# A change to a kernel

A Trainium2 kernel in raw Bass. Each change is traced through the code before it is run; then its result is given, and at the end why.

## The inputs

From the reference program:

~~~python
kernel_name = 'mk_metaformer_d1_conv_nhwc128_r4_08b6ea'
~~~

The reference program's inputs, by name, type and shape:

~~~text
x: float32 [1, 128, 128, 32]
L0_conv_Z_mask_row: float32 [1, 128, 128]
L0_conv_ln1_w: float32 [32]
L0_conv_ln1_b: float32 [32]
L0_conv_lrp_w: float32 [64, 32]
L0_conv_lrp_b: float32 [64]
L0_conv_gate_w: float32 [64, 32]
L0_conv_gate_b: float32 [64]
L0_conv_og_w: float32 [32, 32]
L0_conv_og_b: float32 [32]
L0_conv_ln2_w: float32 [32]
L0_conv_ln2_b: float32 [32]
L0_conv_op_w: float32 [32, 32]
L0_conv_out_bias: float32 [32]
L0_ffn_router_w: float32 [32, 8]
L0_ffn_router_b: float32 [8]
L0_ffn_expert_w: float32 [8, 32, 32]
L0_ffn_expert_b: float32 [8, 32]
~~~

## The kernel

This version passes the check below. Parts that the changes do not touch are left out, as marked.

~~~python
from contextlib import ExitStack
import concourse.bass as bass
from concourse import mybir
P = 128
N = 128
C = 32
E = 8
R = P // C
F1 = 4 * C
G = 8
JG = N // G
W = JG * C
CH = JG // R
PARTS = 3
KW = R * PARTS * E
LN_C_EPS = 1e-6
LN_EPS = 1e-5
ALU = mybir.AluOpType
ACT = mybir.ActivationFunctionType
F32 = mybir.dt.float32
BF16 = mybir.dt.bfloat16
AX_X = mybir.AxisListType.X
EARLY = [("w1", R * F1), ("b1", R * F1), ("ln1_w", 1), ("ln1_b", 1), ("centre", P), ("mean", P), ("ident", P),
         ("mask", N)]
LATE = [("w4", R * 2 * C), ("router", R * E), ("expert", 2 * C), ("expert_b", 2 * C), ("ln2_w", 1), ("ln2_b", 1),
        ("og_b", R * C), ("out_b", C), ("router_b", E), ("part", PARTS), ("sel", 2 * R * P), ("prio", E)]
def columns(parts):
    at, out = 0, {}
    for name, width in parts:
        out[name] = (at, width)
        at += width
    return out, at
def bass_metaformer(nc, x_k, x_i, early, late, out):
    ecol, EW = columns(EARLY)
    lcol, LW = columns(LATE)
    with ExitStack() as ctx:
        def sb(name, width, dt=F32):
            return ctx.enter_context(nc.sbuf_tensor(name, [P, width], dt))
        def sem(name):
            return ctx.enter_context(nc.semaphore(name))
        def grid(ap, inner=C):
            return ap.rearrange("p (j c) -> p j c", c=inner)
        ps = ctx.enter_context(nc.psum_tensor("ps", [P, 8, 512], F32))
        xk = sb("xk", N * C)
# ... lines 45 to 49 left out
        x1F = lr[:, 0:N * C]
        x1c = lr[:, N * C:2 * N * C]
        early_sb = sb("early_sb", EW)
# ... lines 53 to 55 left out
        gates = sb("gates", 4 * W)
        sq = sb("sq", 2 * W)
        stats = sb("stats", 4 * N)
        nmean, ssum, std, rstd = (stats[:, n * N:(n + 1) * N] for n in range(4))
        ones_b = sb("ones_b", P, BF16)
        ones_f = sb("ones_f", P)
        lnb = sb("lnb", P)
        w1in = sb("w1in", R * F1)
        wexp = sb("wexp", 2 * C)
        w1 = sb("w1m", R * F1)
# ... lines 66 to 74 left out
        logit = sb("logit", N * E)
        tk = [sb(f"tk{n}", N * E) for n in range(3)]
        pair = sb("pair", 4 * N)
        w3 = sb("w3", N * PARTS * E, BF16)
        w3F = sb("w3F", N * N // R, BF16)
        xrep = sb("xrep", R * W)
        def ecp(name):
            a, w = ecol[name]
            return early_sb[:, a:a + w]
        def lcp(name):
            a, w = lcol[name]
            return late_sb[:, a:a + w]
# ... lines 87 to 89 left out
        s_early = sem("early_loaded")
# ... lines 91 to 93 left out
        s_ones = sem("ones_ready")
        s_dve = sem("dve_step")
        s_mean = sem("mean_ready")
        s_sum = sem("sum_ready")
        s_cent = sem("centred")
        s_sq = sem("squares_ready")
        s_var = sem("variance_ready")
        s_std = sem("std_ready")
        s_lnb = sem("shift_ready")
# ... lines 103 to 122 left out
        s_gs = sem("out_gate_ready")
        s_u1 = sem("update_scaled")
# ... lines 125 to 128 left out
        s_f5 = sem("x1F_ready")
        s_c5 = sem("x1_centred")
        s_q5 = sem("x1_squares_ready")
        s_l5 = sem("logits_ready")
        s_v5 = sem("x1_sums_ready")
        s_norm = sem("logits_scaled")
        s_logit = sem("router_logits_ready")
        s_cand = sem("candidates_marked")
        s_rank = sem("candidates_ranked")
        s_rem = sem("remainder_ready")
        s_part = sem("part_ready")
        s_wt = sem("weights_transposed")
        s_wf = sem("w3F_ready")
        s_xh = sem("xhat_ready")
# ... lines 143 to 149 left out
        s_o = sem("result_T_ready")
        s_out = [sem(f"out_stored{n}") for n in range(2)]
        s_rstd = sem("rstd_ready")
        s_diff = sem("logit_difference_ready")
        s_prob = sem("probabilities_ready")
        block = ctx.enter_context(nc.Block())
        SPREAD = [2, 3, 6, 7]
        def prod(slot, n):
            return (tri, triF)[slot][:, n * W:(n + 1) * W]
        def xhat4(slot):
            return xi[:, slot * R * W:(slot + 1) * R * W]
        def w3part(n, part):
            return w3[:, :].rearrange("p (h j n e) -> p h j n e", h=2, n=PARTS, e=E)[:, n, :, part, :]
        yF = sq
        ident_b = sb("ident_b", P, BF16)
        def wait(eng, semaphore, value):
            if not isinstance(value, int) or value > 0:
                eng.wait_ge(semaphore, value)
        def groups(eng, body):
            body(0, 0)
            body(1, 1)
            with eng.Fori(1, G // 2) as turn:
                body(turn * 2, 0)
                body(turn * 2 + 1, 1)
        def ahead(eng, first, then):
            first(0, 0)
            first(1, 1)
            then(0, 0)
            first(2, 0)
            then(1, 1)
            with eng.Fori(1, G // 2 - 1) as turn:
                first(turn * 2 + 1, 1)
                then(turn * 2, 0)
                first(turn * 2 + 2, 0)
                then(turn * 2 + 1, 1)
            first(G - 1, 1)
            then(G - 2, 0)
            then(G - 1, 1)
        def far_ahead(eng, first, then):
            first(0, 0)
            first(1, 1)
            for g in range(2):
                first(g + 2, g)
                then(g, g)
            with eng.Fori(1, G // 2 - 1) as turn:
                for n in range(2):
                    first(turn * 2 + (n + 2), n)
                    then(turn * 2 + n, n)
            then(G - 2, 0)
            then(G - 1, 1)
# ... lines 200 to 214 left out
            after(G - 2, 0)
            before(G - 1, 1)
            after(G - 1, 1)
        def half(slot, p):
            b = 4 * slot + 2 * p
            return ps[:, b:b + 2, :].rearrange("p b (r f) -> p (b r) f", f=F1)
        @block.sync
        def _(sp):
            sp.dma_start(early_sb[:, :], early).then_inc(s_early, 16)
            QW = N * C // 4
            for n in range(4):
                sp.dma_start(xk[:, n * QW:(n + 1) * QW], x_k[:, n * QW:(n + 1) * QW]).then_inc(s_xk[n], 16)
            sp.dma_start(late_sb[:, :], late).then_inc(s_late, 16)
            sp.dma_start(xi[:, :], x_i).then_inc(s_xi, 16)
            def store(g, slot):
                sp.wait_ge(s_o, g + 1)
                sp.dma_start(out[:, bass.ds(g * W, W)], ering[:, slot * W:(slot + 1) * W])\
                    .then_inc(s_out[slot], 16)
            groups(sp, store)
            for stored in s_out:
                sp.wait_ge(stored, 16 * G // 2)
        @block.gpsimd
        def _(pool):
            pool.memset(ones_b[:, :], 1.0).then_inc(s_ones, 1)
            pool.memset(ones_f[:, :], 1.0).then_inc(s_ones, 1)
            QJ = N // 4
            for n in range(4):
                pool.wait_ge(s_mean, n + 1)
                v = grid(xk[:, n * QJ * C:(n + 1) * QJ * C])
                m = nmean[:, n * QJ:(n + 1) * QJ].unsqueeze(2).broadcast_to([P, QJ, C])
                pool.tensor_tensor(v, v, m, ALU.add).then_inc(s_cent, 1)
            def masked(g, slot):
                for p in range(2):
                    pool.wait_ge(s_gate, 2 * g + (p + 1))
                    v = grid(gates[:, (2 * slot + p) * W:(2 * slot + p + 1) * W], 2 * C)
                    m = mask[:, bass.ds(g * JG + 8 * p, 8)].unsqueeze(2).broadcast_to([P, 8, 2 * C])
                    pool.tensor_tensor(v, v, m, ALU.mult).then_inc(s_gm, 1)
            groups(pool, masked)
            pool.wait_ge(s_xi, 16)
            pool.wait_ge(s_trs, 4)
            pool.wait_ge(s_trd, 4)
            def residual(g, slot):
                pool.tensor_tensor(xi[:, bass.ds(g * W, W)], xi[:, bass.ds(g * W, W)],
                                   tri[:, bass.ds(g * W, W)], ALU.add).then_inc(s_res, 1)
            groups(pool, residual)
            HE = N * E // 2
            def shifted(g, slot):
                pool.wait_ge(s_u1, g + 1)
                v = grid(sq[:, slot * W:(slot + 1) * W])
                pool.tensor_tensor(v, v, cb[:, :].unsqueeze(1).broadcast_to([P, JG, C]), ALU.add)\
                    .then_inc(s_u2, 1)
            groups(pool, shifted)
            pool.wait_ge(s_rstd, 1)
            pool.wait_ge(s_l5, 2 * G)
            for n in range(2):
                v = grid(logit[:, n * HE:(n + 1) * HE], E)
                pool.tensor_tensor(v, v, rstd[:, n * N // 2:(n + 1) * N // 2].unsqueeze(2)
                                   .broadcast_to([P, N // 2, E]), ALU.mult).then_inc(s_norm, 1)
            for n in range(2):
                v = grid(logit[:, n * HE:(n + 1) * HE], E)
                pool.wait_ge(s_norm, n + 1)
                pool.tensor_tensor(v, v, lcp("router_b").unsqueeze(1).broadcast_to([P, N // 2, E]),
                                   ALU.add).then_inc(s_logit, 1)
            for at in (0, 2):
                for n in range(2):
                    v = grid(tk[at][:, n * HE:(n + 1) * HE], E)
                    pool.wait_ge(s_cand, at + n + 1)
                    pool.tensor_tensor(v, v, lcp("prio").unsqueeze(1).broadcast_to([P, N // 2, E]),
                                       ALU.mult).then_inc(s_rank, 1)
            def xhat(g, slot):
                wait(pool, s_rep, 4 * g - 4)
                pool.tensor_tensor(xhat4(slot).rearrange("p (j e c) -> p j e c", e=R, c=C),
                                   grid(x1c)[:, bass.ds(g * JG, JG), :].unsqueeze(2).broadcast_to([P, JG, R, C]),
                                   rstd[:, bass.ds(g * JG, JG)].unsqueeze(2).unsqueeze(3).broadcast_to([P, JG, R, C]),
                                   ALU.mult).then_inc(s_xh, 1)
            groups(pool, xhat)
        @block.scalar
        def _(act):
            def square_quarter(n):
                act.wait_ge(s_cent, n + 1)
                act.activation(gates_q(n), xk[:, n * 1024:(n + 1) * 1024], ACT.Square).then_inc(s_sq, 1)
            def gates_q(n):
                return gates[:, (n % 2) * 1024:(n % 2 + 1) * 1024]
            for n in range(4):
                if n >= 2:
                    act.wait_ge(s_sum, n - 1)
                square_quarter(n)
            act.wait_ge(s_var, 1)
            act.activation(std, ssum, ACT.Sqrt).then_inc(s_std, 1)
            def evacuate(g, slot):
                act.wait_ge(s_tp, g + 1)
                act.activation(fring[:, slot * W:(slot + 1) * W], ps[:, 4 * slot, :], ACT.Copy, bias=1.0).then_inc(s_xT, 1)
            def gate(p):
                def body(g, slot):
                    act.wait_ge(s_proj, 2 * g + (p + 1))
                    act.activation(grid(gates[:, (2 * slot + p) * W:(2 * slot + p + 1) * W], 2 * C),
                                   half(slot, p)[:, :, 0:2 * C], ACT.Sigmoid).then_inc(s_gate, 1)
                return body
# ... lines 313 to 317 left out
            def triF_copy(g, slot):
                act.wait_ge(s_t4, g + 1)
                act.activation(triF[:, bass.ds(g * W, W)], ps[:, slot, :], ACT.Copy).then_inc(s_f4, 1)
            def square4(g, slot):
                act.wait_ge(s_c4, g + 1)
                wait(act, s_v4, g - 1)
                act.activation(gates[:, slot * W:(slot + 1) * W], ps[:, 2 + slot, :], ACT.Square).then_inc(s_q4, 1)
            ahead(act, triF_copy, square4)
            act.wait_ge(s_var, 2)
            act.activation(std, ssum, ACT.Sqrt).then_inc(s_std, 1)
            def out_gate(g, slot):
                act.wait_ge(s_go, g + 1)
                wait(act, s_u3, g - 1)
                act.activation(grid(gates[:, slot * W:(slot + 1) * W]),
                               grid(ps[:, 4 + 2 * slot, :]),
                               ACT.Sigmoid).then_inc(s_gs, 1)
            groups(act, out_gate)
            def x1F_copy(g, slot):
                act.wait_ge(s_t5, g + 1)
                act.activation(x1F[:, bass.ds(g * W, W)], ps[:, slot, :], ACT.Copy).then_inc(s_f5, 1)
            def rc(slot):
                return ps[:, 2 + 2 * slot:4 + 2 * slot, 0:2 * R * (C + E)].rearrange("p b (j f) -> p b j f", f=C + E)
            def square5(g, slot):
                act.wait_ge(s_c5, g + 1)
                act.activation(x1c[:, bass.ds(g * W, W)].rearrange("p (b j c) -> p b j c", b=2, c=C),
                               rc(slot)[:, :, :, 0:C], ACT.Copy).then_inc(s_l5, 1)
                act.activation(logit[:, bass.ds(g * JG * E, JG * E)].rearrange("p (b j c) -> p b j c", b=2, c=E),
                               rc(slot)[:, :, :, C:C + E], ACT.Copy).then_inc(s_l5, 1)
                wait(act, s_v5, g - 1)
                act.activation(gates[:, (2 + slot) * W:(3 + slot) * W].rearrange("p (b j c) -> p b j c", b=2, c=C),
                               rc(slot)[:, :, :, 0:C], ACT.Square).then_inc(s_q5, 1)
            ahead(act, x1F_copy, square5)
            act.wait_ge(s_var, 3)
            act.activation(std, ssum, ACT.Sqrt).then_inc(s_std, 1)
            for n in range(2):
                lo, hi = n * N // 2, (n + 1) * N // 2
                act.wait_ge(s_diff, n + 1)
                act.activation(pair[:, 2 * N + lo:2 * N + hi], pair[:, N + lo:N + hi], ACT.Sigmoid,
                               scale=-1.0).then_inc(s_prob, 1)
                act.activation(pair[:, 3 * N + lo:3 * N + hi], pair[:, N + lo:N + hi], ACT.Sigmoid).then_inc(s_prob, 1)
            for part in range(PARTS):
                for n in range(2):
                    act.wait_ge(s_rem, 2 * part + n + 1)
                    act.activation(w3part(n, part), grid(tk[0][:, n * N * E // 2:(n + 1) * N * E // 2], E),
                                   ACT.Copy).then_inc(s_part, 1)
            def w3F_copy(g, slot):
                act.wait_ge(s_wt, g + 1)
                act.activation(w3F[0:KW, bass.ds(g * W, W)], ps[0:KW, slot, 0:W // 2].bitcast(BF16),
                               ACT.Copy).then_inc(s_wf, 1)
            groups(act, w3F_copy)
            def replicate(g, slot):
                for r in range(R):
                    act.wait_ge(s_rep, 4 * g + (r + 1))
                    wait(act, s_pr, 8 * g + (2 * r - 6))
                    act.activation(xrep[:, r * W:(r + 1) * W], ps[:, r % 2, :], ACT.Copy, bias=1.0).then_inc(s_xr, 1)
            def result(g, slot, stored):
                act.wait_ge(s_bk, g + 1)
                wait(act, s_out[slot], 16 * stored)
                act.activation(ering[:, slot * W:(slot + 1) * W], ps[:, 4 + slot, :], ACT.Copy).then_inc(s_o, 1)
# ... lines 377 to 389 left out
        def _(pe):
# ... lines 391 to 419 left out
            def turn_tri(g):
                for q in range(CH):
                    t = pe.transpose(ps[:, g % 2, q * P:(q + 1) * P], tri[:, g * W + q * P:g * W + (q + 1) * P], ident)
                t.then_inc(s_t4, 1)
# ... lines 424 to 446 left out
            def gate_update(g):
                if g >= 2:
                    pe.wait_ge(s_gs, g - 1)
                    pe.wait_ge(s_u1, g - 1)
                for q in range(CH):
                    chunk = triF[:, g * W + q * P:g * W + (q + 1) * P]
                    cols = slice(q * P, (q + 1) * P)
                    pe.matmul(ps[:, 4 + 2 * (g % 2), cols], chunk, w4[:, 0:P], start=True, stop=False)
                    pe.matmul(ps[:, 4 + 2 * (g % 2), cols], ones_b[:, :], bias4[:, :], start=False, stop=True)
                    m = pe.matmul(ps[:, 5 + 2 * (g % 2), cols], chunk, w4[:, P:2 * P], start=True, stop=True)
                m.then_inc(s_go, 1)
            for g in range(G):
                gate_update(g)
            def turn_x1(g):
                pe.wait_ge(s_x1, g + 1)
                for q in range(CH):
                    t = pe.transpose(ps[:, g % 2, q * P:(q + 1) * P], x1[:, g * W + q * P:g * W + (q + 1) * P], ident)
                t.then_inc(s_t5, 1)
            def centre_x1(g):
                pe.wait_ge(s_f5, g + 1)
                if g >= 2:
                    pe.wait_ge(s_q5, g - 1)
                elif g == 0:
                    pe.wait_ge(s_u1, G)
                    pe.wait_ge(s_gs, G)
                    pe.wait_ge(s_q4, G)
                for q in range(CH):
                    m = pe.matmul(ps[:, 2 + 2 * (g % 2) + q // 2, (q % 2) * R * (C + E):(q % 2 + 1) * R * (C + E)],
                                  x1F[:, g * W + q * P:g * W + (q + 1) * P], rcm[:, :], start=True, stop=True)
                m.then_inc(s_c5, 1)
            turn_x1(0)
            for g in range(G):
                if g + 1 < G:
                    if g >= 1:
                        pe.wait_ge(s_f5, g)
                    turn_x1(g + 1)
                centre_x1(g)
            pe.wait_ge(s_part, 2 * PARTS)
            for g in range(G):
                if g >= 2:
                    pe.wait_ge(s_wf, g - 1)
                for q in range(CH):
                    n = g * CH + q
# ... lines 490 to 545 left out
        def _(dve):
            steps = [0]
            def link(ins):
                steps[0] += 1
                ins.then_inc(s_dve, 1)
                dve.wait_ge(s_dve, steps[0])
            def over(small, n, inner):
                return small.unsqueeze(2).broadcast_to([P, n, inner])
# ... lines 554 to 562 left out
                link(dve.tensor_copy(part, value))
                link(dve.scalar_tensor_tensor(out=to, in0=part, scalar=sel[:, 2:3], in1=other,
                                              op0=ALU.mult, op1=ALU.add))
            dve.wait_ge(s_early, 16)
            dve.wait_ge(s_ones, 2)
            link(dve.tensor_scalar(w1in[:, :], ecp("w1"), ecp("ln1_w"), None, ALU.mult))
            dve.tensor_scalar(lnb[:, :], ecp("mean"), ecp("ln1_b"), None, ALU.mult).then_inc(s_lnb, 1)
            QJ = N // 4
            for n in range(4):
                dve.wait_ge(s_xk[n], 16)
                link(dve.tensor_reduce(ssum[:, n * QJ:(n + 1) * QJ], grid(xk[:, n * QJ * C:(n + 1) * QJ * C]),
                                       AX_X, ALU.add))
                dve.tensor_scalar(nmean[:, n * QJ:(n + 1) * QJ], ssum[:, n * QJ:(n + 1) * QJ], -1.0 / C, None,
                                  ALU.mult).then_inc(s_mean, 1)
            dve.wait_ge(s_brow, 1)
            dve.scalar_tensor_tensor(out=w1[:, :], in0=ecp("b1"), scalar=1.0 / C, in1=ps[:, 7, :],
                                     op0=ALU.mult, op1=ALU.add).then_inc(s_w1, 1)
            for n in range(4):
                dve.wait_ge(s_sq, n + 1)
                link(dve.tensor_reduce(ssum[:, n * QJ:(n + 1) * QJ],
                                       grid(gates[:, (n % 2) * 1024:(n % 2 + 1) * 1024]), AX_X, ALU.add))
                dve.engine_nop().then_inc(s_sum, 1)
            def normaliser(scale, shift, turn):
                dve.tensor_scalar(ssum, ssum, scale, shift, ALU.mult, ALU.add).then_inc(s_var, 1)
                dve.wait_ge(s_std, turn)
                link(dve.reciprocal(rstd, std))
            normaliser((1.0 + LN_EPS) / C, LN_C_EPS * LN_EPS, 1)
            def scaled(g, slot):
                wait(dve, s_tp, g - 1)
                dve.tensor_tensor(grid(ering[:, slot * W:(slot + 1) * W]), grid(xk[:, :])[:, bass.ds(g * JG, JG), :],
                                  over(rstd[:, bass.ds(g * JG, JG)], JG, C), ALU.mult).then_inc(s_xs, 1)
            def gated(g, slot):
                for p in range(2):
                    dve.wait_ge(s_gm, 2 * g + (p + 1))
                    dve.tensor_tensor(lr[:, :].rearrange("p (f i) -> p i f", i=N)[:, bass.ds(g * JG + 8 * p, 8), :],
                                      half(slot, p)[:, :, 2 * C:4 * C],
                                      grid(gates[:, (2 * slot + p) * W:(2 * slot + p + 1) * W], 2 * C),
                                      ALU.mult).then_inc(s_lr, 1)
            far_ahead(dve, scaled, gated)
            dve.wait_ge(s_late, 16)
            dve.tensor_scalar(w4in[:, :], lcp("w4"), lcp("ln2_w"), None, ALU.mult)
            link(dve.tensor_scalar(lnb[:, :], ones_f[:, :], lcp("ln2_b"), None, ALU.mult))
            dve.engine_nop().then_inc(s_lnb, 1)
            link(dve.tensor_copy(split_a[:, 0:R * C], lcp("og_b")))
            split_selected(split_a[:, 0:R * C], split_b[:, 0:R * C], part_b[:, 0:R * C], bias4[:, :])
# ... lines 608 to 613 left out
            def sums(squares, done, at):
                def body(g, slot):
                    dve.wait_ge(squares, g + 1)
                    dve.tensor_reduce(ssum[:, bass.ds(g * JG, JG)], grid(gates[:, (at + slot) * W:(at + slot + 1) * W]),
                                      AX_X, ALU.add).then_inc(done, 1)
                return body
            groups(dve, sums(s_q4, s_v4, 0))
            dve.wait_ge(s_v4, G)
            dve.tensor_scalar(ssum, ssum, 1.0 / C, LN_EPS, ALU.mult, ALU.add).then_inc(s_var, 1)
            dve.wait_ge(s_brow, 5)
            link(dve.scalar_tensor_tensor(out=wexp[:, :], in0=lcp("expert_b"), scalar=1.0 / C, in1=ps[:, 7, 0:2 * C],
                                          op0=ALU.mult, op1=ALU.add))
# ... lines 626 to 628 left out
            link(dve.tensor_copy(w4[:, P:2 * P], ps[:, 5, P:2 * P]))
            link(dve.tensor_copy(rv[:, :, 0:C], centre.rearrange("p (r c) -> p r c", c=C)))
            dve.tensor_copy(rv[:, :, C:C + E], ps[:, 6, 0:R * E].rearrange("p (r e) -> p r e", e=E)).then_inc(s_w4, 1)
            dve.wait_ge(s_std, 2)
            link(dve.reciprocal(rstd, std))
            def update(g, slot):
                dve.wait_ge(s_go, g + 1)
                wait(dve, s_x1, g - 1)
                dve.tensor_tensor(grid(sq[:, slot * W:(slot + 1) * W]),
                                  grid(ps[:, 5 + 2 * slot, :]),
                                  over(rstd[:, bass.ds(g * JG, JG)], JG, C), ALU.mult).then_inc(s_u1, 1)
            def close(g, slot):
                dve.wait_ge(s_u2, g + 1)
                dve.wait_ge(s_gs, g + 1)
                v = sq[:, slot * W:(slot + 1) * W]
                dve.tensor_tensor(v, v, gates[:, slot * W:(slot + 1) * W], ALU.mult).then_inc(s_u3, 1)
                dve.wait_ge(s_res, g + 1)
                dve.wait_ge(s_u3, g + 1)
                dve.tensor_tensor(x1[:, bass.ds(g * W, W)], v, xi[:, bass.ds(g * W, W)], ALU.add).then_inc(s_x1, 1)
            ahead(dve, update, close)
            groups(dve, sums(s_q5, s_v5, 2))
            dve.wait_ge(s_v5, G)
            normaliser(1.0 / C, LN_EPS, 3)
            dve.engine_nop().then_inc(s_rstd, 1)
            HN = N // 2
            def of(tile, n, inner=E):
                return tile[:, n * HN * inner:(n + 1) * HN * inner]
            def each(tile, n):
                return grid(of(tile, n), E)
            best, gap, p1, p2 = (pair[:, n * N:(n + 1) * N] for n in range(4))
            top = ssum
            first, rest, second = tk
            def candidates(values, largest, to, n):
                link(dve.tensor_reduce(of(largest, n, 1), each(values, n), AX_X, ALU.max))
                dve.tensor_tensor(each(to, n), each(values, n), over(of(largest, n, 1), HN, E),
                                  ALU.is_equal).then_inc(s_cand, 1)
            def pick(to, n, count):
                dve.wait_ge(s_rank, count)
                link(dve.tensor_reduce(of(top, n, 1), each(to, n), AX_X, ALU.max))
                link(dve.tensor_tensor(each(to, n), each(to, n), over(of(top, n, 1), HN, E), ALU.is_equal))
            for n in range(2):
                dve.wait_ge(s_logit, n + 1)
                candidates(logit, best, first, n)
            for n in range(2):
                pick(first, n, n + 1)
                link(dve.scalar_tensor_tensor(out=of(rest, n), in0=of(first, n), scalar=-1e30, in1=of(logit, n),
                                              op0=ALU.mult, op1=ALU.add))
                candidates(rest, gap, second, n)
            for n in range(2):
                dve.wait_ge(s_cand, 3 + n)
                dve.tensor_tensor(of(gap, n, 1), of(gap, n, 1), of(best, n, 1), ALU.subtract).then_inc(s_diff, 1)
            for n in range(2):
                pick(second, n, n + 3)
            for n in range(2):
                dve.wait_ge(s_prob, 2 * n + 2)
                link(dve.tensor_tensor(each(first, n), each(first, n), over(of(p1, n, 1), HN, E), ALU.mult))
                link(dve.tensor_tensor(each(second, n), each(second, n), over(of(p2, n, 1), HN, E), ALU.mult))
                dve.tensor_tensor(of(first, n), of(first, n), of(second, n), ALU.add).then_inc(s_rem, 1)
            for part in range(PARTS - 1):
                for n in range(2):
                    dve.wait_ge(s_part, 2 * part + n + 1)
                    dve.tensor_tensor(each(first, n), each(first, n), w3part(n, part), ALU.subtract).then_inc(s_rem, 1)
            def products(g, slot):
                wait(dve, s_y, g - 1)
                for r in range(R):
                    dve.wait_ge(s_xr, 4 * g + (r + 1))
                    for h in range(2):
                        n = 2 * r + h
                        dve.wait_ge(s_wb, 8 * g + (n + 1))
                        dve.tensor_tensor(prod(slot, n), ps[:, SPREAD[n % 4], :], xrep[:, r * W:(r + 1) * W],
                                          ALU.mult).then_inc(s_pr, 1)
            def add_x1(g, slot):
                dve.wait_ge(s_y, g + 1)
                wait(dve, s_bk, g - 1)
                dve.tensor_tensor(yF[:, slot * W:(slot + 1) * W], ps[:, 4 + slot, :],
                                  x1F[:, bass.ds(g * W, W)], ALU.add).then_inc(s_yf, 1)
            ahead(dve, products, add_x1)
_OUT = ((1, N, N, C), "float32")
def kernel(**inputs):
# ... lines 708 to 713 left out
    def blocks(m):
        out = _np.zeros((R, m.shape[0], R, m.shape[1]), f32)
        for r in range(R):
            out[r, :, r, :] = m
        return out.reshape(R * m.shape[0], R * m.shape[1])
    def rows(v, times=1):
        return _np.tile(v, times)[None, :].repeat(P, axis=0)
    def column(v):
        return _np.tile(v, R)[:, None]
    ident = _np.eye(P, dtype=f32)
    centre = blocks(_np.eye(C, dtype=f32) - _np.full((C, C), 1.0 / C, f32))
    part = _np.eye(P, PARTS, dtype=f32)
# ... lines 726 to 730 left out
    prio = rows(_np.arange(E, 0, -1).astype(f32))
    fields = {
        "w1": blocks(_np.concatenate([a["gate_w"].T, a["lrp_w"].T], axis=1)),
        "b1": blocks(_np.tile(_np.concatenate([a["gate_b"], a["lrp_b"]]), (C, 1))),
# ... lines 735 to 753 left out
    args = [nc.dram_tensor(n, v.shape, _mybir.dt.from_np(v.dtype), kind="ExternalInput").ap()
            for n, v in arrays.items()]
    out = nc.dram_tensor("out_0", (N, N * C), _mybir.dt.from_np(_np.dtype(_OUT[1])), kind="ExternalOutput").ap()
# ... lines 757 to 760 left out
~~~

## The check

Each version is built for the chip and then run in the instruction-level simulator with its race detector on. The run must end, and the outputs must be finite and agree with the reference within bounds. A version can fail by a data race, a semaphore race, a deadlock, NaN or inf, wrong values, a read of memory that it has not written, or a refusal by the build. The simulator fills memory that was never written with NaN and refuses most reads of bytes that still belong to an earlier tile.

## Change 1, to the kernel above

~~~diff
--- before.py
+++ after.py
@@ -95,7 +95,7 @@
         s_dve = sem("dve_step")
         s_mean = sem("mean_ready")
         s_sum = sem("sum_ready")
-        s_cent = sem("centred")
+        s_cent = [sem(f"centred{n}") for n in range(4)]
         s_sq = sem("squares_ready")
         s_var = sem("variance_ready")
         s_std = sem("std_ready")
@@ -131,12 +131,13 @@
         s_q5 = sem("x1_squares_ready")
         s_l5 = sem("logits_ready")
         s_v5 = sem("x1_sums_ready")
-        s_norm = sem("logits_scaled")
-        s_logit = sem("router_logits_ready")
-        s_cand = sem("candidates_marked")
-        s_rank = sem("candidates_ranked")
-        s_rem = sem("remainder_ready")
-        s_part = sem("part_ready")
+        s_cand, s_rank, s_diff, s_prob, s_rem, s_part = (
+            [sem(f"{name}{n}") for n in range(2)] for name in
+            ("candidates_marked", "candidates_ranked", "logit_difference_ready", "probabilities_ready",
+             "remainder_ready", "part_ready"))
+        s_rstd1 = sem("mixer_rstd_ready")
+        s_var5 = sem("x1_variance_ready")
+        s_std5 = sem("x1_std_ready")
         s_wt = sem("weights_transposed")
         s_wf = sem("w3F_ready")
         s_xh = sem("xhat_ready")
@@ -150,8 +151,6 @@
         s_o = sem("result_T_ready")
         s_out = [sem(f"out_stored{n}") for n in range(2)]
         s_rstd = sem("rstd_ready")
-        s_diff = sem("logit_difference_ready")
-        s_prob = sem("probabilities_ready")
         block = ctx.enter_context(nc.Block())
         SPREAD = [2, 3, 6, 7]
         def prod(slot, n):
@@ -186,8 +185,6 @@
             then(G - 2, 0)
             then(G - 1, 1)
         def far_ahead(eng, first, then):
-            first(0, 0)
-            first(1, 1)
             for g in range(2):
                 first(g + 2, g)
                 then(g, g)
@@ -215,15 +212,23 @@
             after(G - 2, 0)
             before(G - 1, 1)
             after(G - 1, 1)
+        QJ = N // 4
+        HN = N // 2
+        X1_LAG = 2
+        def centre_quarter(eng, n):
+            v = grid(xk[:, n * QJ * C:(n + 1) * QJ * C])
+            m = nmean[:, n * QJ:(n + 1) * QJ].unsqueeze(2).broadcast_to([P, QJ, C])
+            return eng.tensor_tensor(v, v, m, ALU.add)
         def half(slot, p):
             b = 4 * slot + 2 * p
             return ps[:, b:b + 2, :].rearrange("p b (r f) -> p (b r) f", f=F1)
         @block.sync
         def _(sp):
-            sp.dma_start(early_sb[:, :], early).then_inc(s_early, 16)
             QW = N * C // 4
             for n in range(4):
                 sp.dma_start(xk[:, n * QW:(n + 1) * QW], x_k[:, n * QW:(n + 1) * QW]).then_inc(s_xk[n], 16)
+                if n == 1:
+                    sp.dma_start(early_sb[:, :], early).then_inc(s_early, 16)
             sp.dma_start(late_sb[:, :], late).then_inc(s_late, 16)
             sp.dma_start(xi[:, :], x_i).then_inc(s_xi, 16)
             def store(g, slot):
@@ -237,12 +242,9 @@
         def _(pool):
             pool.memset(ones_b[:, :], 1.0).then_inc(s_ones, 1)
             pool.memset(ones_f[:, :], 1.0).then_inc(s_ones, 1)
-            QJ = N // 4
-            for n in range(4):
-                pool.wait_ge(s_mean, n + 1)
-                v = grid(xk[:, n * QJ * C:(n + 1) * QJ * C])
-                m = nmean[:, n * QJ:(n + 1) * QJ].unsqueeze(2).broadcast_to([P, QJ, C])
-                pool.tensor_tensor(v, v, m, ALU.add).then_inc(s_cent, 1)
+            for n in (1, 2):
+                pool.wait_ge(s_mean, n)
+                centre_quarter(pool, n).then_inc(s_cent[n], 1)
             def masked(g, slot):
                 for p in range(2):
                     pool.wait_ge(s_gate, 2 * g + (p + 1))
@@ -257,30 +259,19 @@
                 pool.tensor_tensor(xi[:, bass.ds(g * W, W)], xi[:, bass.ds(g * W, W)],
                                    tri[:, bass.ds(g * W, W)], ALU.add).then_inc(s_res, 1)
             groups(pool, residual)
-            HE = N * E // 2
             def shifted(g, slot):
                 pool.wait_ge(s_u1, g + 1)
                 v = grid(sq[:, slot * W:(slot + 1) * W])
                 pool.tensor_tensor(v, v, cb[:, :].unsqueeze(1).broadcast_to([P, JG, C]), ALU.add)\
                     .then_inc(s_u2, 1)
             groups(pool, shifted)
-            pool.wait_ge(s_rstd, 1)
-            pool.wait_ge(s_l5, 2 * G)
             for n in range(2):
-                v = grid(logit[:, n * HE:(n + 1) * HE], E)
-                pool.tensor_tensor(v, v, rstd[:, n * N // 2:(n + 1) * N // 2].unsqueeze(2)
-                                   .broadcast_to([P, N // 2, E]), ALU.mult).then_inc(s_norm, 1)
-            for n in range(2):
-                v = grid(logit[:, n * HE:(n + 1) * HE], E)
-                pool.wait_ge(s_norm, n + 1)
-                pool.tensor_tensor(v, v, lcp("router_b").unsqueeze(1).broadcast_to([P, N // 2, E]),
-                                   ALU.add).then_inc(s_logit, 1)
-            for at in (0, 2):
-                for n in range(2):
-                    v = grid(tk[at][:, n * HE:(n + 1) * HE], E)
-                    pool.wait_ge(s_cand, at + n + 1)
-                    pool.tensor_tensor(v, v, lcp("prio").unsqueeze(1).broadcast_to([P, N // 2, E]),
-                                       ALU.mult).then_inc(s_rank, 1)
+                for at in (0, 2):
+                    v = grid(tk[at][:, n * HN * E:(n + 1) * HN * E], E)
+                    pool.wait_ge(s_cand[n], at // 2 + 1)
+                    pool.tensor_tensor(v, v, lcp("prio").unsqueeze(1).broadcast_to([P, HN, E]),
+                                       ALU.mult).then_inc(s_rank[n], 1)
+            pool.wait_ge(s_rstd, 2)
             def xhat(g, slot):
                 wait(pool, s_rep, 4 * g - 4)
                 pool.tensor_tensor(xhat4(slot).rearrange("p (j e c) -> p j e c", e=R, c=C),
@@ -291,16 +282,17 @@
         @block.scalar
         def _(act):
             def square_quarter(n):
-                act.wait_ge(s_cent, n + 1)
-                act.activation(gates_q(n), xk[:, n * 1024:(n + 1) * 1024], ACT.Square).then_inc(s_sq, 1)
-            def gates_q(n):
-                return gates[:, (n % 2) * 1024:(n % 2 + 1) * 1024]
-            for n in range(4):
-                if n >= 2:
-                    act.wait_ge(s_sum, n - 1)
-                square_quarter(n)
-            act.wait_ge(s_var, 1)
-            act.activation(std, ssum, ACT.Sqrt).then_inc(s_std, 1)
+                act.wait_ge(s_cent[n], 1)
+                wait(act, s_sum, n - 1)
+                act.activation(gates[:, (n % 2) * QJ * C:(n % 2 + 1) * QJ * C], xk[:, n * QJ * C:(n + 1) * QJ * C],
+                               ACT.Square).then_inc(s_sq, 1)
+            def root(n, ready, done, count):
+                act.wait_ge(ready, count)
+                act.activation(std[:, n * HN:(n + 1) * HN], ssum[:, n * HN:(n + 1) * HN], ACT.Sqrt).then_inc(done, 1)
+            for n in range(2):
+                square_quarter(2 * n)
+                square_quarter(2 * n + 1)
+                root(n, s_var, s_std, n + 1)
             def evacuate(g, slot):
                 act.wait_ge(s_tp, g + 1)
                 act.activation(fring[:, slot * W:(slot + 1) * W], ps[:, 4 * slot, :], ACT.Copy, bias=1.0).then_inc(s_xT, 1)
@@ -323,48 +315,63 @@
                 wait(act, s_v4, g - 1)
                 act.activation(gates[:, slot * W:(slot + 1) * W], ps[:, 2 + slot, :], ACT.Square).then_inc(s_q4, 1)
             ahead(act, triF_copy, square4)
-            act.wait_ge(s_var, 2)
-            act.activation(std, ssum, ACT.Sqrt).then_inc(s_std, 1)
+            for n in range(2):
+                root(n, s_var, s_std, 3 + n)
             def out_gate(g, slot):
                 act.wait_ge(s_go, g + 1)
                 wait(act, s_u3, g - 1)
                 act.activation(grid(gates[:, slot * W:(slot + 1) * W]),
                                grid(ps[:, 4 + 2 * slot, :]),
                                ACT.Sigmoid).then_inc(s_gs, 1)
-            groups(act, out_gate)
             def x1F_copy(g, slot):
                 act.wait_ge(s_t5, g + 1)
-                act.activation(x1F[:, bass.ds(g * W, W)], ps[:, slot, :], ACT.Copy).then_inc(s_f5, 1)
-            def rc(slot):
-                return ps[:, 2 + 2 * slot:4 + 2 * slot, 0:2 * R * (C + E)].rearrange("p b (j f) -> p b j f", f=C + E)
+                act.activation(x1F[:, g * W:(g + 1) * W], ps[:, slot, :], ACT.Copy).then_inc(s_f5, 1)
+            rc = ps[:, 2:4, 0:2 * R * (C + E)].rearrange("p b (j f) -> p b j f", f=C + E)
             def square5(g, slot):
                 act.wait_ge(s_c5, g + 1)
-                act.activation(x1c[:, bass.ds(g * W, W)].rearrange("p (b j c) -> p b j c", b=2, c=C),
-                               rc(slot)[:, :, :, 0:C], ACT.Copy).then_inc(s_l5, 1)
-                act.activation(logit[:, bass.ds(g * JG * E, JG * E)].rearrange("p (b j c) -> p b j c", b=2, c=E),
-                               rc(slot)[:, :, :, C:C + E], ACT.Copy).then_inc(s_l5, 1)
+                act.activation(x1c[:, g * W:(g + 1) * W].rearrange("p (b j c) -> p b j c", b=2, c=C),
+                               rc[:, :, :, 0:C], ACT.Copy).then_inc(s_l5, 1)
+                act.activation(logit[:, g * JG * E:(g + 1) * JG * E].rearrange("p (b j c) -> p b j c", b=2, c=E),
+                               rc[:, :, :, C:C + E], ACT.Copy).then_inc(s_l5, 1)
                 wait(act, s_v5, g - 1)
                 act.activation(gates[:, (2 + slot) * W:(3 + slot) * W].rearrange("p (b j c) -> p b j c", b=2, c=C),
-                               rc(slot)[:, :, :, 0:C], ACT.Square).then_inc(s_q5, 1)
-            ahead(act, x1F_copy, square5)
-            act.wait_ge(s_var, 3)
-            act.activation(std, ssum, ACT.Sqrt).then_inc(s_std, 1)
-            for n in range(2):
-                lo, hi = n * N // 2, (n + 1) * N // 2
-                act.wait_ge(s_diff, n + 1)
+                               rc[:, :, :, 0:C], ACT.Square).then_inc(s_q5, 1)
+            for t in range(G + X1_LAG + 1):
+                if t < G:
+                    out_gate(t, t % 2)
+                if t == G:
+                    root(0, s_var5, s_std5, 1)
+                if X1_LAG <= t < G + X1_LAG:
+                    x1F_copy(t - X1_LAG, (t - X1_LAG) % 2)
+                if t > X1_LAG:
+                    square5(t - X1_LAG - 1, (t - X1_LAG - 1) % 2)
+            root(1, s_var5, s_std5, 2)
+            def probabilities(n):
+                lo, hi = n * HN, (n + 1) * HN
+                act.wait_ge(s_diff[n], 1)
                 act.activation(pair[:, 2 * N + lo:2 * N + hi], pair[:, N + lo:N + hi], ACT.Sigmoid,
-                               scale=-1.0).then_inc(s_prob, 1)
-                act.activation(pair[:, 3 * N + lo:3 * N + hi], pair[:, N + lo:N + hi], ACT.Sigmoid).then_inc(s_prob, 1)
+                               scale=-1.0).then_inc(s_prob[n], 1)
+                act.activation(pair[:, 3 * N + lo:3 * N + hi], pair[:, N + lo:N + hi], ACT.Sigmoid)\
+                   .then_inc(s_prob[n], 1)
+            def round_part(n, part):
+                act.wait_ge(s_rem[n], part + 1)
+                act.activation(w3part(n, part), grid(tk[0][:, n * HN * E:(n + 1) * HN * E], E),
+                               ACT.Copy).then_inc(s_part[n], 1)
+            def w3F_copy(g):
+                act.wait_ge(s_wt, g + 1)
+                act.activation(w3F[0:KW, g * W:(g + 1) * W], ps[0:KW, g % 2, 0:W // 2].bitcast(BF16),
+                               ACT.Copy).then_inc(s_wf, 1)
+            probabilities(0)
+            round_part(0, 0)
+            round_part(0, 1)
+            probabilities(1)
+            round_part(0, 2)
+            for g in range(G // 2):
+                w3F_copy(g)
             for part in range(PARTS):
-                for n in range(2):
-                    act.wait_ge(s_rem, 2 * part + n + 1)
-                    act.activation(w3part(n, part), grid(tk[0][:, n * N * E // 2:(n + 1) * N * E // 2], E),
-                                   ACT.Copy).then_inc(s_part, 1)
-            def w3F_copy(g, slot):
-                act.wait_ge(s_wt, g + 1)
-                act.activation(w3F[0:KW, bass.ds(g * W, W)], ps[0:KW, slot, 0:W // 2].bitcast(BF16),
-                               ACT.Copy).then_inc(s_wf, 1)
-            groups(act, w3F_copy)
+                round_part(1, part)
+            for g in range(G // 2, G):
+                w3F_copy(g)
             def replicate(g, slot):
                 for r in range(R):
                     act.wait_ge(s_rep, 4 * g + (r + 1))
@@ -455,8 +462,6 @@
                     pe.matmul(ps[:, 4 + 2 * (g % 2), cols], ones_b[:, :], bias4[:, :], start=False, stop=True)
                     m = pe.matmul(ps[:, 5 + 2 * (g % 2), cols], chunk, w4[:, P:2 * P], start=True, stop=True)
                 m.then_inc(s_go, 1)
-            for g in range(G):
-                gate_update(g)
             def turn_x1(g):
                 pe.wait_ge(s_x1, g + 1)
                 for q in range(CH):
@@ -464,25 +469,25 @@
                 t.then_inc(s_t5, 1)
             def centre_x1(g):
                 pe.wait_ge(s_f5, g + 1)
-                if g >= 2:
-                    pe.wait_ge(s_q5, g - 1)
-                elif g == 0:
-                    pe.wait_ge(s_u1, G)
-                    pe.wait_ge(s_gs, G)
+                wait(pe, s_q5, g)
+                if g == 0:
                     pe.wait_ge(s_q4, G)
                 for q in range(CH):
-                    m = pe.matmul(ps[:, 2 + 2 * (g % 2) + q // 2, (q % 2) * R * (C + E):(q % 2 + 1) * R * (C + E)],
+                    m = pe.matmul(ps[:, 2 + q // 2, (q % 2) * R * (C + E):(q % 2 + 1) * R * (C + E)],
                                   x1F[:, g * W + q * P:g * W + (q + 1) * P], rcm[:, :], start=True, stop=True)
                 m.then_inc(s_c5, 1)
-            turn_x1(0)
+            for t in range(G + X1_LAG + 1):
+                if t < G:
+                    gate_update(t)
+                if X1_LAG <= t < G + X1_LAG:
+                    g = t - X1_LAG
+                    wait(pe, s_f5, g - 1)
+                    turn_x1(g)
+                if t > X1_LAG:
+                    centre_x1(t - X1_LAG - 1)
             for g in range(G):
-                if g + 1 < G:
-                    if g >= 1:
-                        pe.wait_ge(s_f5, g)
-                    turn_x1(g + 1)
-                centre_x1(g)
-            pe.wait_ge(s_part, 2 * PARTS)
-            for g in range(G):
+                if g % (G // 2) == 0:
+                    pe.wait_ge(s_part[g // (G // 2)], PARTS)
                 if g >= 2:
                     pe.wait_ge(s_wf, g - 1)
                 for q in range(CH):
@@ -563,30 +568,46 @@
                 link(dve.tensor_copy(part, value))
                 link(dve.scalar_tensor_tensor(out=to, in0=part, scalar=sel[:, 2:3], in1=other,
                                               op0=ALU.mult, op1=ALU.add))
-            dve.wait_ge(s_early, 16)
-            dve.wait_ge(s_ones, 2)
-            link(dve.tensor_scalar(w1in[:, :], ecp("w1"), ecp("ln1_w"), None, ALU.mult))
-            dve.tensor_scalar(lnb[:, :], ecp("mean"), ecp("ln1_b"), None, ALU.mult).then_inc(s_lnb, 1)
-            QJ = N // 4
-            for n in range(4):
+            def sum_quarter(n):
                 dve.wait_ge(s_xk[n], 16)
                 link(dve.tensor_reduce(ssum[:, n * QJ:(n + 1) * QJ], grid(xk[:, n * QJ * C:(n + 1) * QJ * C]),
                                        AX_X, ALU.add))
-                dve.tensor_scalar(nmean[:, n * QJ:(n + 1) * QJ], ssum[:, n * QJ:(n + 1) * QJ], -1.0 / C, None,
-                                  ALU.mult).then_inc(s_mean, 1)
+                m = dve.tensor_scalar(nmean[:, n * QJ:(n + 1) * QJ], ssum[:, n * QJ:(n + 1) * QJ], -1.0 / C, None,
+                                      ALU.mult)
+                if n in (1, 2):
+                    m.then_inc(s_mean, 1)
+                else:
+                    link(m)
+                    centre_quarter(dve, n).then_inc(s_cent[n], 1)
+            def sum_squares(n):
+                dve.wait_ge(s_sq, n + 1)
+                dve.tensor_reduce(ssum[:, n * QJ:(n + 1) * QJ], grid(gates[:, (n % 2) * QJ * C:(n % 2 + 1) * QJ * C]),
+                                  AX_X, ALU.add).then_inc(s_sum, 1)
+            def variance(n, scale, shift, done):
+                link(dve.tensor_scalar(half_of(ssum, n), half_of(ssum, n), scale, shift, ALU.mult, ALU.add))
+                dve.engine_nop().then_inc(done, 1)
+            def half_of(stat, n):
+                return stat[:, n * HN:(n + 1) * HN]
+            def normaliser(n, ready, count, done):
+                dve.wait_ge(ready, count)
+                dve.reciprocal(half_of(rstd, n), half_of(std, n)).then_inc(done, 1)
+                dve.wait_ge(done, count)
+            sum_quarter(0)
+            sum_quarter(1)
+            dve.wait_ge(s_early, 16)
+            link(dve.tensor_scalar(w1in[:, :], ecp("w1"), ecp("ln1_w"), None, ALU.mult))
+            dve.tensor_scalar(lnb[:, :], ecp("mean"), ecp("ln1_b"), None, ALU.mult).then_inc(s_lnb, 1)
+            sum_quarter(2)
+            sum_squares(0)
+            sum_quarter(3)
+            sum_squares(1)
+            first_norm = ((1.0 + LN_EPS) / C, LN_C_EPS * LN_EPS)
+            dve.wait_ge(s_sum, 2)
+            variance(0, *first_norm, s_var)
             dve.wait_ge(s_brow, 1)
             dve.scalar_tensor_tensor(out=w1[:, :], in0=ecp("b1"), scalar=1.0 / C, in1=ps[:, 7, :],
                                      op0=ALU.mult, op1=ALU.add).then_inc(s_w1, 1)
-            for n in range(4):
-                dve.wait_ge(s_sq, n + 1)
-                link(dve.tensor_reduce(ssum[:, n * QJ:(n + 1) * QJ],
-                                       grid(gates[:, (n % 2) * 1024:(n % 2 + 1) * 1024]), AX_X, ALU.add))
-                dve.engine_nop().then_inc(s_sum, 1)
-            def normaliser(scale, shift, turn):
-                dve.tensor_scalar(ssum, ssum, scale, shift, ALU.mult, ALU.add).then_inc(s_var, 1)
-                dve.wait_ge(s_std, turn)
-                link(dve.reciprocal(rstd, std))
-            normaliser((1.0 + LN_EPS) / C, LN_C_EPS * LN_EPS, 1)
+            normaliser(0, s_std, 1, s_rstd1)
             def scaled(g, slot):
                 wait(dve, s_tp, g - 1)
                 dve.tensor_tensor(grid(ering[:, slot * W:(slot + 1) * W]), grid(xk[:, :])[:, bass.ds(g * JG, JG), :],
@@ -598,6 +619,13 @@
                                       half(slot, p)[:, :, 2 * C:4 * C],
                                       grid(gates[:, (2 * slot + p) * W:(2 * slot + p + 1) * W], 2 * C),
                                       ALU.mult).then_inc(s_lr, 1)
+            scaled(0, 0)
+            scaled(1, 1)
+            sum_squares(2)
+            sum_squares(3)
+            dve.wait_ge(s_sum, 4)
+            variance(1, *first_norm, s_var)
+            normaliser(1, s_std, 2, s_rstd1)
             far_ahead(dve, scaled, gated)
             dve.wait_ge(s_late, 16)
             dve.tensor_scalar(w4in[:, :], lcp("w4"), lcp("ln2_w"), None, ALU.mult)
@@ -619,7 +647,8 @@
                 return body
             groups(dve, sums(s_q4, s_v4, 0))
             dve.wait_ge(s_v4, G)
-            dve.tensor_scalar(ssum, ssum, 1.0 / C, LN_EPS, ALU.mult, ALU.add).then_inc(s_var, 1)
+            for n in range(2):
+                variance(n, 1.0 / C, LN_EPS, s_var)
             dve.wait_ge(s_brow, 5)
             link(dve.scalar_tensor_tensor(out=wexp[:, :], in0=lcp("expert_b"), scalar=1.0 / C, in1=ps[:, 7, 0:2 * C],
                                           op0=ALU.mult, op1=ALU.add))
@@ -629,8 +658,8 @@
             link(dve.tensor_copy(w4[:, P:2 * P], ps[:, 5, P:2 * P]))
             link(dve.tensor_copy(rv[:, :, 0:C], centre.rearrange("p (r c) -> p r c", c=C)))
             dve.tensor_copy(rv[:, :, C:C + E], ps[:, 6, 0:R * E].rearrange("p (r e) -> p r e", e=E)).then_inc(s_w4, 1)
-            dve.wait_ge(s_std, 2)
-            link(dve.reciprocal(rstd, std))
+            for n in range(2):
+                normaliser(n, s_std, 3 + n, s_rstd1)
             def update(g, slot):
                 dve.wait_ge(s_go, g + 1)
                 wait(dve, s_x1, g - 1)
@@ -645,12 +674,15 @@
                 dve.wait_ge(s_res, g + 1)
                 dve.wait_ge(s_u3, g + 1)
                 dve.tensor_tensor(x1[:, bass.ds(g * W, W)], v, xi[:, bass.ds(g * W, W)], ALU.add).then_inc(s_x1, 1)
-            ahead(dve, update, close)
-            groups(dve, sums(s_q5, s_v5, 2))
-            dve.wait_ge(s_v5, G)
-            normaliser(1.0 / C, LN_EPS, 3)
-            dve.engine_nop().then_inc(s_rstd, 1)
-            HN = N // 2
+            def sums5(g):
+                sums(s_q5, s_v5, 2)(g, g % 2)
+            for t in range(G + 1):
+                if t < G:
+                    update(t, t % 2)
+                if t > 0:
+                    close(t - 1, (t - 1) % 2)
+                if X1_LAG + 1 < t < G:
+                    sums5(t - X1_LAG - 2)
             def of(tile, n, inner=E):
                 return tile[:, n * HN * inner:(n + 1) * HN * inner]
             def each(tile, n):
@@ -661,33 +693,53 @@
             def candidates(values, largest, to, n):
                 link(dve.tensor_reduce(of(largest, n, 1), each(values, n), AX_X, ALU.max))
                 dve.tensor_tensor(each(to, n), each(values, n), over(of(largest, n, 1), HN, E),
-                                  ALU.is_equal).then_inc(s_cand, 1)
+                                  ALU.is_equal).then_inc(s_cand[n], 1)
             def pick(to, n, count):
-                dve.wait_ge(s_rank, count)
+                dve.wait_ge(s_rank[n], count)
                 link(dve.tensor_reduce(of(top, n, 1), each(to, n), AX_X, ALU.max))
                 link(dve.tensor_tensor(each(to, n), each(to, n), over(of(top, n, 1), HN, E), ALU.is_equal))
-            for n in range(2):
-                dve.wait_ge(s_logit, n + 1)
+            def first_candidates(n):
+                link(dve.tensor_tensor(each(logit, n), each(logit, n), over(half_of(rstd, n), HN, E), ALU.mult))
+                link(dve.tensor_tensor(each(logit, n), each(logit, n),
+                                       lcp("router_b").unsqueeze(1).broadcast_to([P, HN, E]), ALU.add))
                 candidates(logit, best, first, n)
-            for n in range(2):
-                pick(first, n, n + 1)
+            def second_candidates(n):
+                pick(first, n, 1)
                 link(dve.scalar_tensor_tensor(out=of(rest, n), in0=of(first, n), scalar=-1e30, in1=of(logit, n),
                                               op0=ALU.mult, op1=ALU.add))
                 candidates(rest, gap, second, n)
-            for n in range(2):
-                dve.wait_ge(s_cand, 3 + n)
-                dve.tensor_tensor(of(gap, n, 1), of(gap, n, 1), of(best, n, 1), ALU.subtract).then_inc(s_diff, 1)
-            for n in range(2):
-                pick(second, n, n + 3)
-            for n in range(2):
-                dve.wait_ge(s_prob, 2 * n + 2)
+                dve.wait_ge(s_cand[n], 2)
+                dve.tensor_tensor(of(gap, n, 1), of(gap, n, 1), of(best, n, 1), ALU.subtract).then_inc(s_diff[n], 1)
+            def weigh(n):
+                dve.wait_ge(s_prob[n], 2)
                 link(dve.tensor_tensor(each(first, n), each(first, n), over(of(p1, n, 1), HN, E), ALU.mult))
                 link(dve.tensor_tensor(each(second, n), each(second, n), over(of(p2, n, 1), HN, E), ALU.mult))
-                dve.tensor_tensor(of(first, n), of(first, n), of(second, n), ALU.add).then_inc(s_rem, 1)
-            for part in range(PARTS - 1):
-                for n in range(2):
-                    dve.wait_ge(s_part, 2 * part + n + 1)
-                    dve.tensor_tensor(each(first, n), each(first, n), w3part(n, part), ALU.subtract).then_inc(s_rem, 1)
+                dve.tensor_tensor(of(first, n), of(first, n), of(second, n), ALU.add).then_inc(s_rem[n], 1)
+            def remainder(n, part):
+                dve.wait_ge(s_part[n], part + 1)
+                dve.tensor_tensor(each(first, n), each(first, n), w3part(n, part), ALU.subtract).then_inc(s_rem[n], 1)
+            dve.wait_ge(s_v5, G // 2)
+            variance(0, 1.0 / C, LN_EPS, s_var5)
+            sums5(G - 4)
+            normaliser(0, s_std5, 1, s_rstd)
+            first_candidates(0)
+            sums5(G - 3)
+            sums5(G - 2)
+            second_candidates(0)
+            sums5(G - 1)
+            dve.wait_ge(s_v5, G)
+            variance(1, 1.0 / C, LN_EPS, s_var5)
+            pick(second, 0, 2)
+            normaliser(1, s_std5, 2, s_rstd)
+            first_candidates(1)
+            weigh(0)
+            remainder(0, 0)
+            second_candidates(1)
+            remainder(0, 1)
+            pick(second, 1, 2)
+            weigh(1)
+            remainder(1, 0)
+            remainder(1, 1)
             def products(g, slot):
                 wait(dve, s_y, g - 1)
                 for r in range(R):
~~~

### Trace

1. The diff, hunk by hunk.
 - Semaphores: `s_cent` becomes four; the router semaphores become pairs; `s_norm`, `s_logit` go; `s_rstd1`, `s_var5`, `s_std5` are new.
 - `far_ahead` loses its two leading `first` calls; `centre_quarter`, QJ=32, HN=64, X1_LAG=2 are added.
 - sync: the early DMA moves behind xk quarter 1.
 - pool: centres quarters 1 and 2 only; logit scaling goes; ranking runs per half; xhat waits `s_rstd` 2.
 - scalar: roots per half; out_gate, x1F_copy, square5 interleave; rc is fixed at banks 2-3; rounding per half.
 - PE: gate_update, turn_x1, centre_x1 interleave; w3 transposes wait per half.
 - DVE: new statistics order, interleaved update/close/sums5, router by half.

2. First statistics. Do waits form a cycle? DVE `sum_quarter(0)` links `nmean`, centres, and increments `s_cent[0]`. Quarter 1 raises `s_mean` to 1, quarter 2 to 2, and the pool waits 1 then 2. ACT squares 0 and 1, then root(0) needs `s_var` 1. DVE reaches it after `sum_squares(0)`, `sum_quarter(3)`, `sum_squares(1)` and `s_sum` 2, none of which needs root(0). Squares 2 and 3 wait `s_sum` 1 and 2, so gates halves of 1024 columns are free. DVE then does scaled 0 and 1, `sum_squares` 2 and 3, variance(1). No cycle in the printed lines.

3. Does `scaled` read its own engine's centring unfenced? scaled(0), scaled(1) read pixels 0-31, quarter 0. DVE has passed `s_sq` 1, which follows `s_cent[0]` on ACT. Quarter 3 is read at g=6, after `s_sq` 4. rstd half 0 is fenced by `dve.wait_ge(done, count)` with count 1, half 1 with count 2.

4. `far_ahead` now starts at first(2,0). DVE calls scaled(0,0) and scaled(1,1) itself just before. The printed text has no other caller; ACT's evacuate calls lie in left-out lines.

5. Removed `dve.wait_ge(s_ones, 2)`: who orders the later DVE read of `ones_f` in the lnb line? Pool memsets precede its quarter-1 centring; DVE passes `s_sq` 2, which follows `s_cent[1]`. Each Q7 core works through its instructions in order, and an instruction completes only when all eight are done, so completion of the centring covers the memsets. The first brow product reads operands in hidden lines; its visible input lnb uses early data. gate_update's `ones_b` read comes much later down the same chain.

6. Early data: DVE waits `s_early` before w1in. sum_quarter 0 and 1 use only xk, ssum and nmean, so nothing reads it sooner.

7. Second statistics: variance(0), variance(1) bring `s_var` to 3 and 4; roots wait exactly 3 and 4, giving `s_std` 3 and 4; normaliser waits the same, `s_rstd1` 3, 4. ssum is not rewritten until sums5(0), after DVE has waited for `s_std`.

8. Interleave, trip by trip. t=2: PE gate(2) needs gs 1, u1 1; turn_x1(0) needs x1 1, from DVE close(0) at t=1. ACT out_gate(2) needs go 3, u3 1, then x1F_copy(0). t=3: gate(3) issues before turn_x1(1) and centre_x1(0), whose f5 1 came at ACT t=2. DVE t=4: update(4) needs go 5, so PE must finish t=3; it can. sums5(0) needs q5 1, made at ACT t=3. ACT t=5 square5(2) needs v5 1, given at DVE t=4. t=7: square5(4) needs v5 3, given at DVE t=6; sums5(3) needs q5 4, made at ACT t=6.

9. Tail: after the loop v5 is 4, so variance(0) sets `s_var5` to 1. ACT at t=8 runs root(0) first, having done square5(4) at t=7; sums5(4) therefore proceeds, then `s_std5` 1 arrives. square5(6) needs v5 5, met by sums5(4); square5(7) needs v5 6, met by sums5(5) ahead of second_candidates(0). root(1) needs var5 2, set after sums5(7). The chain finishes.

10. PSUM: gate_update uses banks 4-7, guarded by gs and u1 at g-1. turn_x1(g) writes bank g%2 after f5 g-1. centre_x1 now writes banks 2-3 each group after `wait(pe, s_q5, g)`; the three ACT reads end with the q5 one, and ACT is strict FIFO. At g=0, `s_q4` G clears the square4 reads. Are banks 4-7 still known free afterwards, with the u1/gs waits gone? turn_x1(7) waits x1 8, and close(7) waited gs 8 and follows update(7). Banks 2-3: `s_part[0]` 3 follows square5(7) on ACT.

11. SBUF lifetime: x1F and x1c now fill lr while gate_update still reads triF. Could they alias? The final phase writes tri and triF as prod while x1F and x1c are live inputs, and lr holds both whole, so a pass there needs them apart. The x1 definition is left out; in any placement group g is transposed before its copy or centred copy is written.

12. `s_l5` lost its wait. DVE reads logit half 0 after q5 5; logit groups 0-3 precede those q5 increments on FIFO ACT. Half 1 follows q5 8. Pool xhat waits `s_rstd` 2, after both. Pool's xhat also overwrites xi only after close(7).

13. rstd reuse: half 0 is rewritten after update(7); std half 0 was read before. `top` aliases ssum: pick on half 0 comes after `s_std5` 1, half 1 after `s_std5` 2.

14. Router: pool order is cand[0] 1, cand[0] 2, cand[1] 1, cand[1] 2; DVE produces them in that order. DVE weigh(0) needs prob[0] 2; remainder(0,0) needs part[0] 1; second_candidates(1) gives diff[1] before ACT's probabilities(1) is needed; remainder(0,1) needs part[0] 2, issued by ACT before probabilities(1). round_part(0,2) needs rem[0] 3. PE transposes 0-3, ACT copies them with wf releasing slots; then part[1] 3 releases groups 4-7. Every increment has one engine behind it. The bias add and scale are linked, and `router_b` sits behind `s_late`.

15. Nothing printed fails. The riskiest access is the single-buffered rc in banks 2-3 overwritten by centre_x1, closed by `wait(pe, s_q5, g)`. Residual doubt lies in hidden PE and ACT lines and in whether same-engine completion order covers the dropped `s_ones` and `s_l5` waits for the detector. The forecast is a pass.

Verdict before the run: it passes the check (chance of passing: 84 in 100).

### Result

The version passed the check.

## Why change 1 passed

A near version failed with a data race:

~~~text
RaceCondition: Single-core race (core 0)
READ(stats) without proper synchronization with prior op WRITE(stats) which is DVE instruction #115, but this READ is only synchronized with DVE instructions through #112.
Prior Instruction I-1885 : DVE TensorReduce wait:S[x1_squares_ready]>=4 out=[dt.float32@stats_set+176:[[512, 128], [1, 16]]] in=[dt.float32@gates_set+1536:[[2048, 128], [32, 16], [1, 32]]] op=AluOpType.add axis=AxisListType.X  update:S[x1_sums_ready]++1
[cut]
~~~

From that version to this one:

~~~diff
--- before.py
+++ after.py
@@ -682,5 +682,5 @@
                 if t > 0:
                     close(t - 1, (t - 1) % 2)
-                if t > X1_LAG + 1:
+                if X1_LAG + 1 < t < G:
                     sums5(t - X1_LAG - 2)
             def of(tile, n, inner=E):
@@ -719,6 +719,5 @@
                 dve.wait_ge(s_part[n], part + 1)
                 dve.tensor_tensor(each(first, n), each(first, n), w3part(n, part), ALU.subtract).then_inc(s_rem[n], 1)
-            sums5(G - 5)
-            dve.wait_ge(s_v5, G // 2 + 0)
+            dve.wait_ge(s_v5, G // 2)
             variance(0, 1.0 / C, LN_EPS, s_var5)
             sums5(G - 4)
~~~

The place most easily broken is the new split of the x1 sums, where `variance(0, ...)` reads half of `ssum` while later groups are still to be summed. In this version `if X1_LAG + 1 < t < G` runs `sums5` at t = 4 to 7, groups 0 to 3. Then `dve.wait_ge(s_v5, G // 2)` waits for 4, exactly the number issued, so every write of half 0 is complete. `sums5(G - 4)` follows and writes only half 1.

The near version ran t = 4 to 8, groups 0 to 4, then `sums5(G - 5)`, group 3 again. `s_v5` would reach 6, yet the wait still asked for 4, which the earlier sums meet. The message shows the unfenced write: `stats_set+176` is 128 + 48, group 3 of `ssum`, fed from `gates_set+1536`, the block `at + slot` = 3 (slot 1). It is likely the repeated sum: synchronisation through #112 fits close(7)'s first instruction, three before it. The cut message does not name the reader; likely it is the variance of half 0.

The rule, from the message: a DVE read of what DVE wrote needs a wait, direct or through another engine, or an explicit drain that covers the write. The Trainium skill's Vector engine page likewise says the DRAIN after every DVE op does not make such a read safe.

The trace in hindsight. The forecast was right. Step 9 decided it: "after the loop v5 is 4", which recounts correctly from step 8's trips, groups 0 to 3 at t = 4 to 7. Step 15 ranked the reuse of banks 2-3 as riskiest, while the near version broke at the sums count. Steps 4, 5 and 11 rested partly on left-out lines. The pass settles, for the checker, step 15's doubt about the dropped `s_ones` and `s_l5` waits and the hidden lines; it settles nothing about the chip.

To carry over. When a reduction is split so that part is consumed early, list every trip that has issued a write before the wait and check that the awaited count includes the last write to the bytes read. A repeated or extra trip that writes those bytes before the wait leaves an unchanged count too low.
